# A change to a kernel

A Trainium2 kernel in raw Bass. Each change is traced through the code before it is run; then its result is given, and at the end why.

## The inputs

From the reference program:

~~~python
kernel_name = 'mk_seq_postln_d1_jaxref_r8_3904c6'
_drawn_inputs = setup_inputs
def setup_inputs(seed: int=0):
    np.random.seed(seed)
    _w = jnp.asarray
    def _L0_attn_setup():
        import jax, jax.numpy as jnp
        import numpy as np
        D_MODEL, N_HEADS, BATCH, SEQ = (128, 16, 2, 256)
        def get_freqs(seq, n_dim):
            inv_freq = 1.0 / 10000.0 ** (jnp.arange(0, n_dim, 2, dtype=jnp.float32) / n_dim)
            pos = jnp.arange(seq, dtype=jnp.float32)
            return pos[:, None] * inv_freq[None, :]
        def rope(x, freq):
            cos = jnp.cos(freq)[None, :, None, :]
            sin = jnp.sin(freq)[None, :, None, :]
            x1, x2 = (x[..., ::2], x[..., 1::2])
            r1 = x1 * cos - x2 * sin
            r2 = x1 * sin + x2 * cos
            return jnp.stack([r1, r2], axis=-1).reshape(x.shape)
        key = jax.random.key(seed)
        ks = jax.random.split(key, 5)
        w_scale = 0.01
        return {'x': jax.random.normal(ks[0], (BATCH, SEQ, D_MODEL), dtype=jnp.float32), 'qw': jax.random.normal(ks[1], (D_MODEL, D_MODEL), dtype=jnp.float32) * w_scale, 'kw': jax.random.normal(ks[2], (D_MODEL, D_MODEL), dtype=jnp.float32) * w_scale, 'vw': jax.random.normal(ks[3], (D_MODEL, D_MODEL), dtype=jnp.float32) * w_scale, 'ow': jax.random.normal(ks[4], (D_MODEL, D_MODEL), dtype=jnp.float32) * w_scale}
    _L0_attn_in = _L0_attn_setup()
    def _L0_ffn_setup():
        import jax, jax.numpy as jnp
        import numpy as np
        B, S, D, F, E, K = (4, 256, 128, 512, 4, 2)
        key = jax.random.key(seed)
        k = jax.random.split(key, 6)
        x = jax.random.normal(k[0], (B, S, D), jnp.float32)
        router_w = jax.random.normal(k[1], (D, E), jnp.float32) * D ** (-0.5)
        router_b = jnp.zeros((E,), jnp.float32)
        w1 = jax.random.normal(k[2], (E, D, F), jnp.float32) * 0.02
        w3 = jax.random.normal(k[3], (E, D, F), jnp.float32) * 0.02
        w2 = jax.random.normal(k[4], (E, F, D), jnp.float32) * 0.02
        return {'x': x, 'router_w': router_w, 'router_b': router_b, 'w1': w1, 'w3': w3, 'w2': w2}
    _L0_ffn_in = _L0_ffn_setup()
    _d = {'L0_attn_x': _L0_attn_in['x'], 'L0_attn_qw': _L0_attn_in['qw'], 'L0_attn_kw': _L0_attn_in['kw'], 'L0_attn_vw': _L0_attn_in['vw'], 'L0_attn_ow': _L0_attn_in['ow'], 'L0_ffn_router_w': _L0_ffn_in['router_w'], 'L0_ffn_router_b': _L0_ffn_in['router_b'], 'L0_ffn_w1': _L0_ffn_in['w1'], 'L0_ffn_w3': _L0_ffn_in['w3'], 'L0_ffn_w2': _L0_ffn_in['w2']}
    _x0 = _d['L0_attn_x']
    _d['L0_attn_x'] = jax.random.normal(jax.random.fold_in(jax.random.key(seed), 1), (2, 1024, 128), dtype=_x0.dtype)
    del _x0
    return _d
def setup_inputs(seed=0):
    import zlib
    import numpy as np
    out = dict(_drawn_inputs(seed))
    spreads = {'L0_ffn_router_b': (0.0, 0.8)}
    factors = {'L0_attn_qw': 8.0,
     'L0_attn_kw': 8.0,
     'L0_attn_vw': 8.0,
     'L0_attn_ow': 8.0,
     'L0_ffn_router_w': 8.0,
     'L0_ffn_w1': 6.408,
     'L0_ffn_w3': 6.392,
     'L0_ffn_w2': 6.372}
    for name, (base, spread) in spreads.items():
        noise = np.random.default_rng([zlib.crc32(name.encode()), seed]).standard_normal(out[name].shape)
        drawn = base * np.exp(spread * noise) if base else spread * noise
        out[name] = jnp.asarray(drawn.astype(out[name].dtype))
    for name, factor in factors.items():
        out[name] = (out[name] * factor).astype(out[name].dtype)
    return out
~~~

## The kernel

This version passes the check below. Parts that the changes do not touch are left out, as marked.

~~~python
from contextlib import ExitStack
import numpy as np
import concourse.bass as bass
from concourse import mybir
F32 = mybir.dt.float32
F32R = mybir.dt.float32r
BF16 = mybir.dt.bfloat16
ALU = mybir.AluOpType
ACT = mybir.ActivationFunctionType
AX = mybir.AxisListType
P = 128
B, S, D = 2, 1024, 128
H = 16
DH = D // H
E, F = 4, 512
T = B * S
EPS = 1e-5
GH = 4
QD = P // GH
NG = H // GH
GROUPS = B * NG
CH = 512
NC = S // CH
CHUNKS = T // CH
TI = CH // P
NPR = 2
HR = P // NPR
# ... lines 28 to 38 left out
FT = F // P
UNITS = E * FT
# ... lines 41 to 49 left out
T_UNITS = [(c, kt, h) for c, kt in T_TILES for h in range(GH // t_heads(c, kt))]
T_END = [sum(u[:2] in T_TILES[:t + 1] for u in T_UNITS) for t in range(len(T_TILES))]
NS = len(S_UNITS)
NT = len(T_UNITS)
# ... lines 54 to 60 left out
C_STEPS = 16
C_AT = [2 + 16 * r // 14 for r in range(C_STEPS)]
PROJ_FIRST = 4
# ... lines 64 to 73 left out
E_LAST = 3
WARM = (CH - QB, CH - QB, P)
RES_FROM = 2
def stage_plan(with_s, with_t):
# ... lines 78 to 104 left out
    for x, ((c, kt, h), ahead) in enumerate(t_units):
        at = T_UNITS.index((c, kt, h)) + NT * ahead
        plan.append(("T", c, kt, h, ahead))
        if not with_s and at in C_AT:
# ... lines 109 to 130 left out
def steady_plan(order, done=0):
    s_units, small = iter(S_UNITS), iter([("MROWS", NC - 1), ("MROWS", 0)])
    t_units = iter([(*u, 0) for u in T_UNITS[T_END[done]:]] + [(*u, 1) for u in T_UNITS[:T_END[0]]])
    tiles, use, plan = iter(T_TILES[done + 1 if done else 0:]), iter(range(len(order))), []
    for letter in order:
        if letter == "s":
            plan.append(("S", *next(s_units)))
        if letter == "t":
            plan.append(("T", *next(t_units)))
# ... lines 140 to 146 left out
    return plan + [("END",)]
PROLOGUE = stage_plan(True, False)
STEADY = steady_plan(STEADY_ORDER)
assert [sum(x[0] == k for x in STEADY) for k in ("S", "T", "PV", "MROWS")] == [NS, NT, NPV, 2]
FIRST = steady_plan(FIRST_ORDER, done=TI - 1)
LAST = stage_plan(False, True)
STAGES = [PROLOGUE, FIRST] + [STEADY] * (GROUPS - 2) + [LAST]
JOBS = [(s, step) for s, plan in enumerate(STAGES) for step in plan if step[0] in ("S", "MROWS")]
JOB = {x: i for i, x in enumerate(JOBS)}
NJOBS = len(JOBS)
LAST_JOBS = sum(s < GROUPS for s, _ in JOBS)
def last_score(s, c):
    return JOB[s, ("S", *S_UNITS[sum(SEG_S[:c + 1]) - 1])]
PIECE = 3 * E * F // (GROUPS - 2)
# ... lines 161 to 176 stand in the diff
    ctx = ExitStack()
    with ctx:
        def sb(name, shape, dt=F32):
            return ctx.enter_context(nc.sbuf_tensor(name, shape, dt))
        def sem(name):
            return ctx.enter_context(nc.semaphore(name))
# ... lines 183 to 189 left out
        def halves(ch, e):
            parts = 2 if (ch, e) == (CHUNKS - 1, E - 1) else 1
            return [slice(k * CH // parts, (k + 1) * CH // parts) for k in range(parts)]
        def ring(s, step):
            return small_bank if s == GROUPS else job_bank[JOB[s, step] % SB]
        q_dram = nc.dram_tensor("q_scratch", (B * H * DH, PRODUCTS, S), BF16).ap()
# ... lines 196 to 201 stand in the diff
        tri = sb("tri", [P, 2, E * E])
        wqk = sb("wqk", [P, 4, D])
        wv, wo = sb("wv", [P, D]), sb("wo", [P, D])
        rw, rb = sb("rw", [P, E]), sb("rb", [P, E])
        xT = sb("xT", [P, T])
        x_res = sb("x_res", [P, T // P, D])
        w_raw = sb("w_raw", [P, PIECE])
        w_hi, w_lo = sb("w_hi", [P, 3 * E * F], F32R), sb("w_lo", [P, 3 * E * F], F32R)
        by_sb = sb("by_sb", [P, 2, 2, CH])
        by_cos, by_sin = by_sb[:, 0, :, :], by_sb[:, 1, :, :]
        roped = sb("roped", [P, 2, CH])
        q_flat = [sb(f"q_op{u}", [P, NPR * S], F32R) for u in range(2)]
        q_op = [flat[:, :].bitcast(BF16).rearrange("p (c k i q) -> p c k i q", c=NC, i=2, q=QB) for flat in q_flat]
        k_flat = [sb(f"k_op{u}", [P, NPR * S // 2], F32R) for u in range(2)]
        k_op = [flat[:, :].bitcast(BF16).rearrange("p (r t) -> p r t", r=NPR) for flat in k_flat]
        v_op = [sb(f"v_op{u}", [P, KT, GH, QD]) for u in range(2)]
        num = sb("num", [P, PB, GH, CH])
        early = num[:, 0:PB - 1, :, :].rearrange("p i h t -> p (i h t)").bitcast(BF16)\
            .rearrange("p (n r t) -> p n r t", n=2 * CHUNKS, r=PARTS)
# ... lines 221 to 224 left out
        def rope_part(n, r):
            if n < 2 * NC:
# ... lines 227 to 229 left out
            return late_turn[n - PROJ_FIRST][1].bitcast(BF16)[:, r * CH:(r + 1) * CH]
        maxima = sb("maxima", [P, 2, NPR, S // QB])
        neg_max, rest = sb("neg_max", [P, NPR, NB]), sb("rest", [P, NPR, NB])
# ... lines 233 to 239 stand in the diff
        x1_hi = [q_flat[0][:, ch * CH:(ch + 1) * CH] for ch in range(CHUNKS)]
        x1_lo = [k_flat[ch // 2][:, ch % 2 * CH:(ch % 2 + 1) * CH] for ch in range(CHUNKS)]
        stats, y_stats = (sb(n, [P, TI, 6]) for n in ("stats", "y_stats"))
        mv, y_mv = (sb(n, [P, TI, 2]) for n in ("mv", "y_mv"))
        veps, rstd, y_veps, y_rstd = (sb(n, [P, TI]) for n in ("veps", "rstd", "y_veps", "y_rstd"))
        minus_half = sb("minus_half", [P, TI])
        logits = sb("logits", [P, TI, E])
        gt, ge = sb("gt", [P, TI, E, E]), sb("ge", [P, TI, E, E])
        rank, chosen = sb("rank", [P, TI, E]), sb("chosen", [P, TI, E])
        top, gate_w, second = sb("top", [P, TI]), sb("gate_w", [P, TI, E]), sb("second", [P, TI])
        gates, gates_t = sb("gates", [P, E, TI]), sb("gates_t", [E * TI, P])
        hid_hi, hid_lo = q_flat[1][:, :].rearrange("p (n t) -> p n t", n=HB), sb("hid_lo", [P, HB, CH], F32R)
# ... lines 252 to 255 left out
        ld_v, ld_res, ld_small = (sem(n) for n in ("ld_v", "ld_res", "ld_small"))
        ld_proj = [sem(f"ld_proj_{x}") for x in "qk"]
        ld_tab = [sem(f"ld_tab{c}") for c in range(NC)]
        ld_x = [sem(f"ld_x{ch}") for ch in range(CHUNKS)]
        ld_w = sem("ld_w")
        zeros_stored = sem("zeros_stored")
        ops_filled = sem("ops_filled")
        q_loaded = [[sem(f"q_loaded{u}{c}") for c in range(NC)] for u in range(2)]
        k_loaded = [[sem(f"k_loaded{u}{c}") for c in range(NC)] for u in range(2)]
        v_laid = [sem(f"v_laid{u}") for u in range(2)]
        rot_ready, proj_ready, turned, roped_ready, rest_ready = (sem(n) for n in (
            "rot_ready", "proj_ready", "turned", "roped_ready", "rest_ready"))
        part_ready = [sem(f"part_ready{r}") for r in range(PARTS)]
        late_turned, late_step, late_ready = sem("late_turned"), sem("late_step"), sem("late_ready")
        parts_stored = [[sem(f"parts_stored{i}{x}") for x in "qk"] for i in range(CHUNKS)]
        v_proj, v_cleared, v_copied = (sem(n) for n in ("v_proj", "v_cleared", "v_copied"))
        job_ready, job_read = sem("job_ready"), sem("job_read")
# ... lines 273 to 278 stand in the diff
        w_split, w_hi_done, causal_cleared = sem("w_split"), sem("w_hi_done"), sem("causal_cleared")
        c_mg, c_mgs, c_y, c_var, c_rstd, c_x1, c_x1t, c_hi, c_log, c_lo, c_tanh, c_top = (
            sem(n) for n in ("c_mg", "c_mgs", "c_y", "c_var", "c_rstd", "c_x1", "c_x1t",
                             "c_hi", "c_log", "c_lo", "c_tanh", "c_top"))
        g_turned, g_copied, g_stored = sem("g_turned"), sem("g_copied"), sem("g_stored")
        g_loaded = [[sem(f"g_loaded{i}{e}") for e in range(E)] for i in range(2)]
        c_done, c_x1s = sem("c_done"), sem("c_x1s")
        f_ab, f_silu, f_hid, f_hi, f_lo, f_eo, f_tr, f_y = (sem(n) for n in (
            "f_ab", "f_silu", "f_hid", "f_hi", "f_lo", "f_eo", "f_tr", "f_y"))
        f_w2 = sem("f_w2")
        c_step, f_step = sem("c_step"), sem("f_step")
        f_var, f_rstd, f_z = sem("f_var"), sem("f_rstd"), sem("f_z")
        out_stored = sem("out_stored")
# ... lines 292 to 295 left out
        def load_q(eng, n, u, c):
            for h in range(GH):
                pr, i = divmod(h, 2)
                at = (n * GH + h) * DH
                eng.dma_start(q_op[u][i * HR:i * HR + KROWS, c, pr * NB:(pr + 1) * NB, i, :],
                              q_dram[at:at + DH, :, c * CH:(c + 1) * CH].rearrange("d r t -> (d r) t"))\
# ... lines 302 to 305 left out
        def load_k(eng, n, u, c):
            cols = slice(c * CH, (c + 1) * CH)
            by_pair = k_dram[n * GH * DH:(n + 1) * GH * DH, :, cols].rearrange("(p i d) r t -> i (d r) p t", p=NPR, i=2)
# ... lines 309 to 312 left out
        def _(sp):
            sp.dma_start(wqk[:, 0, :], qw).then_inc(ld_proj[0], 16)
            sp.dma_start(xT[0:P // 2, 0:CH], x_feat[0:P // 2, 0:CH]).then_inc(ld_x[0], 16)
            for ch in range(1, CHUNKS):
                sp.dma_start(xT[:, ch * CH:(ch + 1) * CH], x_feat[:, ch * CH:(ch + 1) * CH]).then_inc(ld_x[ch], 16)
# ... lines 318 to 322 left out
            for dst, src in ((ident[:, :], ident_d), (causal[:, CH - QB:CH], mask_d)):
                sp.dma_start(dst, src).then_inc(ld_small, 16)
# ... lines 325 to 347 left out
            for n in range(2, 2 * NC):
# ... lines 349 to 367 left out
            for dst, src in ((wo[:, :], ow), (rw[:, :], router_w),
                             (tri[:, :, :], tri_d), (rb[:, :], router_b.partition_broadcast(P))):
                sp.dma_start(dst, src).then_inc(ld_small, 16)
            def gather_heads(n):
# ... lines 372 to 381 stand in the diff
                for step in plan:
                    if step[0] == "MROWS":
                        send_rows(s, step, u if step[1] == 0 else v)
# ... lines 385 to 390 stand in the diff
                        if s + 1 == NG:
                            for ch in range(NC, CHUNKS):
# ... lines 393 to 395 left out
                        if s == 2:
                            for block_n in range(PROJ_FIRST, 2 * CHUNKS):
                                store(block_n)
                    if step == ("T", 1, TI, 0, 0):
                        sp.wait_ge(t_ready, NT * n + T_END[2 * TI - 1])
                        load_k(sp, s + 1, v, 0)
                        sp.wait_ge(w_split, 1 + n)
# ... lines 403 to 408 stand in the diff
                        load_k(sp, s + 1, v, 1)
            def spread_gates(ch):
# ... lines 411 to 413 left out
                for e in range(E):
                    sp.dma_start(gate_rows[ch % 2][:, e, :], g_dram[ch, e, :].partition_broadcast(P))\
# ... lines 416 to 421 stand in the diff
                sp.dma_start(out[ch * CH:ch * CH + tiles * P, :].rearrange("(t p) d -> p t d", p=P), z_sb[:, 0:tiles, :])\
                    .then_inc(out_stored, 16)
            for s in range(1, GROUPS + 1):
                stage(STAGES[s], s, s % 2, load=s < GROUPS - 1)
            for ch in range(0, CHUNKS):
# ... lines 427 to 430 left out
            store_out(CHUNKS - 1)
            sp.wait_ge(out_stored, 16 * (CHUNKS + 1) + 16)
        @block.gpsimd
        def _(pool):
# ... lines 435 to 442 left out
            def late_block(k):
                n, r = PROJ_FIRST + k // LATE_STEPS, k % LATE_STEPS
                at = n - PROJ_FIRST
                cols = slice(n // 2 % NC * CH, (n // 2 % NC + 1) * CH)
                by_cos, by_sin = late_turn[at]
                if r == 0:
                    pool.wait_ge(late_turned, at + 1)
                    ins = pool.tensor_tensor(by_cos, by_cos, cos_sb[:, cols], ALU.mult)
# ... lines 451 to 471 left out
            def lay_v(g, b, u):
                pool.tensor_copy(v_op[u][:, :, :, 0:DH],
                                 v_tok[:, bass.ds(b * KT, KT), bass.ds(g * GH * DH, GH * DH)]
                                 .rearrange("p k (h d) -> p k h d", h=GH)).then_inc(v_laid[u], 1)
# ... lines 476 to 492 left out
            def stage(plan, n, u, split=False):
                done = 0
                for step in plan:
# ... lines 496 to 511 left out
                    if kt >= TI * c and h + 1 == GH // t_heads(c, kt):
# ... lines 513 to 516 left out
                        pool.affine_select(out=tile, in_=tile, compare_op=ALU.is_ge, fill=0.0, base=0,
                                           pattern=[[0, GH], [1, P]], channel_multiplier=-1)\
                            .then_inc(masked, 1)
                    if split and step == ("T", 1, 0, 1, 0):
# ... lines 521 to 526 left out
            pool.wait_ge(v_copied, NC)
            lay_v(0, 0, 0)
            stage(PROLOGUE, -1, 0)
            for n in range(GROUPS - 1):
                stage(STAGES[n + 1], n, 1 - n % 2, split=n > 0)
            def between(ch, r, first=False):
                if r == 3:
                    pool.wait_ge(c_var, ch + 1)
                    pool.tensor_tensor(rstd[:, :], veps[:, :], minus_half[:, :], ALU.pow).then_inc(c_rstd, 1)
            def experts(ch, n):
                if 1 <= n <= UNITS and not (ch == CHUNKS - 1 and n == UNITS):
# ... lines 538 to 542 left out
                if n == RSTD_STEP:
                    pool.wait_ge(f_var, ch + 1)
                    pool.tensor_tensor(y_rstd[:, :], y_veps[:, :], minus_half[:, :], ALU.pow).then_inc(f_rstd, 1)
            pool.wait_ge(ops_filled, 5)
# ... lines 547 to 560 stand in the diff
        @block.scalar
        def _(act):
            act.dma_start(wqk[:, 2, :], kw).then_inc(ld_proj[1], 16)
            act.dma_start(xT[P // 2:P, 0:CH], x_feat[P // 2:P, 0:CH]).then_inc(ld_x[0], 16)
# ... lines 565 to 583 left out
            def copy_turns(n):
                act.wait_ge(proj_ready, n + 1)
                pair, at = 3 + 2 * (n % 2), n - PROJ_FIRST
                act.activation(late_turn[at][0], bank[pair][:, :], ACT.Copy)
                act.activation(late_turn[at][1], bank[pair + 1][:, :], ACT.Copy).then_inc(late_turned, 1)
# ... lines 589 to 606 left out
            for ch in range(NC):
# ... lines 608 to 610 left out
            def stage(plan, n, split=False):
                scale = float(DH) ** -0.5
                for step in plan:
                    if split and step == ("T", 1, 0, 0, 0):
# ... lines 615 to 617 left out
                    if step[0] == "T":
# ... lines 619 to 629 left out
                                       ACT.Exp, scale=scale).then_inc(t_exped, 1)
                    if step[0] == "OCOPY":
                        _, c, ahead = step
# ... lines 633 to 639 stand in the diff
                            if ch == 0:
                                for stored in parts_stored[NC]:
                                    act.wait_ge(stored, PARTS * 16)
# ... lines 643 to 645 left out
                    if step[0] == "C" and step[1] == 12:
                        between(0, 0, 0, step[1])
                    if step[0] == "E":
                        experts_hi(0, step[1])
                        experts_silu(0, step[1])
            for n in range(-1, GROUPS - 1):
                stage(STAGES[n + 1], n, split=n > 0)
            def between(ch, b, c, r):
                turns = bank[7]
                if r == 7:
                    act.wait_ge(c_x1t, 1 + ch + 1)
                    act.activation(x1_hi[ch], turns[:, :], ACT.Copy).then_inc(c_hi, 1)
                if r == 8:
                    act.wait_ge(c_log, 1 + ch)
                    act.wait_ge(c_lo, 1 + ch + 1)
                    act.wait_ge(f_y, (ch - 1) * E + 1)
                    act.activation(x1_tw[:, :], turns[:, :], ACT.Copy).then_inc(c_x1s, 1)
                if r == 12:
                    act.wait_ge(c_top, 1 + ch + 1)
                    act.wait_ge(c_done, ch * 2 + 1)
                    act.activation(gate_w[:, :, :], logits[:, :, :], ACT.Tanh).then_inc(c_tanh, 1)
            def experts_hi(ch, n):
                if 1 <= n <= UNITS:
                    m = n - 1
                    act.wait_ge(f_hid, ch * UNITS + m + 1 + 2)
                    act.wait_ge(f_w2, ch * UNITS + m + 1)
                    act.activation(hid_hi[:, m % HB, :], hid[:, m % HB, :], ACT.Copy).then_inc(f_hi, 1)
            def experts_silu(ch, n):
                if n < UNITS:
                    act.wait_ge(f_ab, ch * UNITS + n + 1)
                    act.wait_ge(f_hid, ch * UNITS + n + 1)
# ... lines 677 to 695 stand in the diff
                for n in range(HEAD, HEAD + UNITS):
                    both(n, i)
            for n in range(HEAD, Z_STEP + 1):
                experts_hi(CHUNKS - 1, n)
                experts_silu(CHUNKS - 1, n)
            act.wait_ge(f_z, 1 + CHUNKS + 1)
            act.dma_start(out[T - CH // 2:T, :].rearrange("(t p) d -> p t d", p=P), z_sb[:, TI // 2:TI, :])\
                .then_inc(out_stored, 16)
        @block.vector
        def _(dve):
# ... lines 706 to 708 left out
            steps = [0]
            def step_done(ins, looped=None):
                steps[0] += 1
                ins.then_inc(dve_step, 1)
                dve.wait_ge(dve_step, steps[0])
# ... lines 714 to 720 left out
            for u in range(2):
                dve.memset(v_op[u][:, :, :, DH:2 * DH], 1.0).then_inc(v_cleared, 1)
# ... lines 723 to 726 left out
            def turns_of(n):
# ... lines 728 to 735 left out
                dve.tensor_tensor(by_cos[:, n % 2, :], bank[pair][:, :], cos_sb[:, cols], ALU.mult)
                dve.tensor_tensor(by_sin[:, n % 2, :], bank[pair + 1][:, :], sin_sb[:, cols], ALU.mult)\
# ... lines 738 to 757 left out
            sum_of_turns(2)
            turns_of(3)
            first_rest(2)
# ... lines 761 to 768 stand in the diff
                        width = s_width(j, half)
                        if s > 0 and c not in seen:
                            seen.add(c)
                            dve.wait_ge(max_split, NC * (s - 1) + c + 1)
                        job = JOB[s, step]
                        dve.wait_ge(job_ready, job + 1)
                        for i, pr in enumerate(prs):
                            at = slice(i * width, (i + 1) * width)
                            if half == c:
                                if j == 0 and i == 0 and plan is PROLOGUE:
                                    dve.wait_ge(ld_small, 16 * 2)
                                ins = dve.tensor_tensor_reduce(
                                    masked_s[job % SB][:, at], ring(s, step)[:, at], causal[:, CH - width:CH],
                                    1.0, LOWEST, ALU.add, ALU.max, maxima[:, half, pr, j:j + 1])
                            else:
                                ins = dve.tensor_reduce(maxima[:, half, pr, j:j + 1], ring(s, step)[:, at],
# ... lines 785 to 794 left out
                        dve.tensor_copy(max_rows[c][:, :], ring(s, step)[0:NPR * PARTS * NB, 0:P]).then_inc(job_read, 1)
                    if step[0] == "C":
# ... lines 797 to 802 stand in the diff
                for i in range(TI):
                    dve.bn_stats(stats[:, i, :], src(i)).then_inc(step_sem, 1)
# ... lines 805 to 810 left out
            def normalise(src, dst, done_sem, mv, rstd, tiles=range(TI)):
                for i in tiles:
                    ins = dve.tensor_scalar(dst(i), src(i), mv[:, i, 0:1], rstd[:, i:i + 1], ALU.subtract, ALU.mult)
                ins.then_inc(done_sem, 1)
            def between(ch, r, first=False):
# ... lines 816 to 819 left out
                    dve.wait_ge(c_step, ch * C_CHAIN + k)
                k = 1 + 2 * TI
# ... lines 822 to 832 stand in the diff
                                           x_res[:, bass.ds(ch * TI, TI), :].rearrange("p i d -> p (i d)"), ALU.add), 1)
                if r == 2:
# ... lines 835 to 848 left out
                a = logits[:, :, :].unsqueeze(2).broadcast_to([P, TI, E, E])
                z = logits[:, :, :].unsqueeze(3).broadcast_to([P, TI, E, E])
                upper = tri[:, 0:1, :].broadcast_to([P, TI, E * E])
                lower = tri[:, 1:2, :].broadcast_to([P, TI, E * E])
# ... lines 853 to 857 left out
                if r == 9:
                    dve.wait_ge(c_log, 1 + ch + 1)
                    then(dve.tensor_tensor(logits[:, :, :], turns[:, 0:TI * E].rearrange("p (i e) -> p i e", i=TI),
                                           rb[:, :].unsqueeze(1).broadcast_to([P, TI, E]), ALU.add), k + 1)
# ... lines 862 to 869 left out
                if r == 11:
# ... lines 871 to 875 left out
                    dve.scalar_tensor_tensor(logits[:, :, :], second[:, :].unsqueeze(2).broadcast_to([P, TI, E]), -0.5,
                                             logits[:, :, :], ALU.mult, ALU.add).then_inc(c_top, 1)
                if r == 13:
                    dve.wait_ge(c_tanh, ch + 1)
                    dve.tensor_scalar(gate_w[:, :, :], gate_w[:, :, :], 0.5, 0.5, ALU.mult, ALU.add)\
# ... lines 881 to 883 left out
                    dve.tensor_tensor(gates[:, :, :].rearrange("p e t -> p t e"), gate_w[:, :, :], chosen[:, :, :],
                                      ALU.mult).then_inc(c_done, 1)
# ... lines 886 to 889 left out
            def experts(ch, n):
                if n < UNITS:
                    dve.wait_ge(f_silu, ch * UNITS + n + 1)
                    dve.wait_ge(f_lo, ch * UNITS + n + 1)
                    dve.tensor_tensor(hid[:, n % HB, :], bank[2 * (n % 2) + 1][:, :], silu_sb[:, n % 2, :],
                                      ALU.mult).then_inc(f_hid, 1)
                if ch == CHUNKS - 1 and n == UNITS:
# ... lines 897 to 902 left out
                if n >= EO_STEP and (n - EO_STEP) % FT == 0 and n < EO_STEP + UNITS:
                    e = (n - EO_STEP) // FT
                    if e == 0:
                        dve.wait_ge(c_x1s, ch + 1)
                    dve.wait_ge(g_loaded[ch % 2][e], 16 * (ch // 2 + 1))
                    dve.wait_ge(f_w2, ch * UNITS + FT * (e + 1) + HB)
# ... lines 909 to 926 stand in the diff
                    dve.wait_ge(out_stored, ch * 16 + 16)
                    dve.wait_ge(f_rstd, ch + 1)
                    for k, half in enumerate(halves(ch, E - 1)):
                        normalise(lambda i: bank[6 + k][:, i * D:(i + 1) * D], lambda i: z_sb[:, i, :], f_z,
                                  y_mv, y_rstd, range(half.start // P, half.stop // P))
            dve.wait_ge(ld_small, 16 * 6)
            dve.wait_ge(ld_res, 16 * CHUNKS)
# ... lines 934 to 947 stand in the diff
        @block.tensor
        def _(pe):
# ... lines 950 to 954 left out
            def project(n):
# ... lines 956 to 962 left out
                for turn in range(2):
                    if ch == 0:
                        pe.wait_ge(rot_ready if turn else ld_proj[is_k], is_k + 1 if turn else 16)
                    ins = pe.matmul(bank[3 + 2 * (n % 2) + turn][:, :], wqk[:, 2 * is_k + turn, :],
                                    xT[:, ch * CH:(ch + 1) * CH], start=True, stop=True)
                ins.then_inc(proj_ready, 1)
            def project_v(ch):
# ... lines 970 to 974 left out
                for i in range(TI):
                    ins = pe.matmul(bank[2][:, i * D:(i + 1) * D],
                                    xT[:, ch * CH + i * P:ch * CH + (i + 1) * P], wv[:, :], start=True, stop=True)
# ... lines 978 to 987 left out
            def stage(plan, s, u, turn_u):
# ... lines 989 to 995 left out
                for step in plan:
# ... lines 997 to 1011 left out
                    if plan is PROLOGUE and step == ("T", 0, 0, 0, 1):
                        pe.wait_ge(v_copied, CHUNKS)
                        pe.wait_ge(late_turned, 2 * CHUNKS - PROJ_FIRST)
                    if step[0] == "T":
# ... lines 1016 to 1023 left out
                        for pr in range(h, h + each):
                            for i in range(2):
                                rows = slice(i * HR, (i + 1) * HR)
# ... lines 1027 to 1032 left out
                    if step[0] == "PV":
# ... lines 1034 to 1038 left out
                        if kt == 0:
                            pe.wait_ge(o_copied, 1 + NC * g + c)
                        pe.wait_ge(t_exped, TB + NT * g + T_END[t])
                        if kt >= TI * c:
                            pe.wait_ge(masked, NC * TI * g + kt + 1)
# ... lines 1044 to 1048 left out
                    if step[0] == "MROWS":
# ... lines 1050 to 1053 left out
                        pe.wait_ge(max_split, NC * g + c + 1)
                        pe.wait_ge(job_read, JOB[s, step] + (SB if s == GROUPS else 1))
# ... lines 1056 to 1067 left out
            def between(ch, r, first=False):
                turns = bank[0] if first else bank[7]
                if r == 14:
                    pe.wait_ge(c_done, 1 + 2 * ch + 2)
                    pe.wait_ge(job_read, SB + NJOBS)
                    pe.transpose(bank[7][0:E * TI, 0:P], gates[:, :, :].rearrange("p e t -> p (e t)"), ident[:, :])\
                        .then_inc(g_turned, 1)
                if r == 1:
                    pe.wait_ge(c_mgs, ch + 1)
                    pe.wait_ge(g_copied, ch)
                    pe.wait_ge(c_top, 1 + ch)
                    for i in range(TI):
                        ins = pe.matmul(turns[:, i * D:(i + 1) * D], mg_t[:, i * P:(i + 1) * P], wo[:, :],
                                        start=True, stop=True)
                    ins.then_inc(c_y, 1)
                if r == 6:
                    pe.wait_ge(c_x1, 1 + ch + 1)
                    for i in range(TI):
                        ins = pe.transpose(turns[:, i * P:(i + 1) * P], x1_w[:, i * P:(i + 1) * P], ident[:, :])
                    ins.then_inc(c_x1t, 1)
                if r == 8:
                    pe.wait_ge(c_x1s, ch + 1)
                    for i in range(TI):
                        ins = pe.matmul(turns[:, i * E:(i + 1) * E], x1_tw[:, i * P:(i + 1) * P], rw[:, :],
                                        start=True, stop=True)
                    ins.then_inc(c_log, 1)
            def experts(ch, n):
                if n < UNITS:
# ... lines 1096 to 1098 left out
                    for w in range(2):
                        at = slice(w * E * F + n * P, w * E * F + (n + 1) * P)
                        for k, (ws, xs) in enumerate(((w_hi, x1_hi), (w_hi, x1_lo), (w_lo, x1_hi))):
                            ins = pe.matmul(bank[2 * (n % 2) + w][:, :], ws[:, at], xs[ch],
                                            start=k == 0, stop=k == 2)
                    ins.then_inc(f_ab, 1)
                if W2_LAG <= n < UNITS + W2_LAG:
                    m = n - W2_LAG
                    e, f = divmod(m, FT)
# ... lines 1108 to 1110 left out
                    at = slice(2 * E * F + m * P, 2 * E * F + (m + 1) * P)
                    for k, (ws, hs) in enumerate(((w_hi, hid_hi), (w_lo, hid_hi), (w_hi, hid_lo))):
                        if k == 2:
                            pe.wait_ge(f_lo, ch * UNITS + m + 1 + HB)
                        ins = pe.matmul(bank[4 + e % 2][:, :], ws[:, at], hs[:, m % HB, :],
                                        start=f == 0 and k == 0, stop=f == FT - 1 and k == 2)
                    ins.then_inc(f_w2, 1)
                if n == TR_STEP:
                    pe.wait_ge(f_z, ch + 1)
                    if ch == CHUNKS - 1:
                        pe.wait_ge(g_copied, CHUNKS)
                    for k, half in enumerate(halves(ch, E - 1)):
# ... lines 1123 to 1127 left out
            pe.wait_ge(w_split, 1 + GROUPS - 2)
            pe.wait_ge(ld_small, 16 * 6)
            stage(LAST, GROUPS, 0, 0)
# ... lines 1131 to 1144 stand in the diff
def kernel(**inputs):
    import concourse.bacc as bacc
    from concourse.bass_utils import run_bass_kernel_spmd
    x = np.ascontiguousarray(inputs["L0_attn_x"])
    tokens = x.reshape(T, D)
    w1 = inputs["L0_ffn_w1"].transpose(1, 0, 2).reshape(D, E * F)
    w3 = inputs["L0_ffn_w3"].transpose(1, 0, 2).reshape(D, E * F)
    w2 = inputs["L0_ffn_w2"].reshape(E * FT, P, D).transpose(1, 0, 2).reshape(P, E * F)
    inv_freq = np.float32(1.0) / np.float32(10000.0) ** (np.arange(0, DH, 2, dtype=np.float32) / np.float32(DH))
    freq = (np.arange(S, dtype=np.float32)[:, None] * inv_freq[None, :]).astype(np.float32)
    row = (np.arange(D) % DH) // 2
    arrays = {
        "x_tok": tokens, "x_feat": np.ascontiguousarray(tokens.T),
# ... lines 1158 to 1160 left out
        "cos_t": np.cos(freq).T[row], "sin_t": np.sin(freq).T[row],
        "ident": np.eye(P, dtype=np.float32),
        "mask": np.where(np.arange(QB)[None, :] > (np.arange(P) % QB)[:, None], np.float32(MASKED), np.float32(0)),
        "tri": np.broadcast_to(np.stack([np.triu(np.ones((E, E), np.float32), 1).ravel(),
                                         np.tril(np.ones((E, E), np.float32), -1).ravel()]), (P, 2, E * E)),
    }
    arrays = {n: np.ascontiguousarray(a) for n, a in arrays.items()}
    nc = bacc.Bacc("TRN2", target_bir_lowering=False, num_devices=1)
    args = [nc.dram_tensor(f"in_{n}", a.shape, mybir.dt.from_np(a.dtype), kind="ExternalInput").ap()
            for n, a in arrays.items()]
    out = nc.dram_tensor("out_tokens", (T, D), F32, kind="ExternalOutput").ap()
    transformer_block(nc, *args, out)
    r = run_bass_kernel_spmd(nc, [{f"in_{n}": a for n, a in arrays.items()}], core_ids=[0])
    return r.results[0]["out_tokens"].reshape(B, S, D)
~~~

## The check

Each version is built for the chip and then run in the instruction-level simulator with its race detector on. The run must end, and the outputs must be finite and agree with the reference within bounds. A version can fail by a data race, a semaphore race, a deadlock, NaN or inf, wrong values, a read of memory that it has not written, or a refusal by the build. The simulator fills memory that was never written with NaN and refuses most reads of bytes that still belong to an earlier tile.

## Change 1, to the kernel above

~~~diff
--- before.py
+++ after.py
@@ -161,16 +161,21 @@
 assert NPV % PB == 0
 W2_LAG = 3
 EO_STEP = FT - 1 + W2_LAG
-TR_STEP = EO_STEP + UNITS - FT + 1
-STAT_STEP = TR_STEP + 1
-VAR_STEP = RSTD_STEP = STAT_STEP + 1
-Z_STEP = VAR_STEP + 1
+TR_STEP = EO_STEP + UNITS - FT + 3
+STAT_STEP = TR_STEP
+VAR_STEP = STAT_STEP + 2
+RSTD_STEP = VAR_STEP + 1
+Z_STEP = RSTD_STEP + 1
+RDEN_STEP = 9
 HEAD = Z_STEP + 1 - UNITS
-NEXT_AT = E_LAST
-def next_steps(n, i):
-    r = n - NEXT_AT
-    return [(i + 1 + r // UNITS, r % UNITS)] if i + 1 + r // UNITS < CHUNKS else []
-assert C_STEPS <= UNITS and EO_STEP + UNITS >= Z_STEP
+PE_NEXT = {1: 3, 6: 10, 8: 13, 14: 18}
+DVE_NEXT = {0: 1, 1: 3, 2: 4, 3: 5, 5: 8, 7: 11, 9: 13, 10: 14, 11: 15, 13: 17, 14: 18}
+ACT_NEXT = {7: 11, 8: 12, 12: 16}
+POOL_NEXT = {3: 6}
+def next_steps(n, i, table):
+    at = i * UNITS + n
+    return [(ch, r) for ch in range(1, CHUNKS) for r, step in table.items() if (ch - 1) * UNITS + step == at]
+assert C_STEPS <= UNITS and STAT_STEP < EO_STEP + 1 + UNITS
 def transformer_block(nc, x_tok, x_feat, qw, kw, vw, ow, router_w, router_b, w_all,
                       cos_t, sin_t, ident_d, mask_d, tri_d, out):
     nc.disable_value_cache = True
@@ -196,6 +201,8 @@
         k_dram = nc.dram_tensor("k_scratch", (B * H * DH, PRODUCTS, S), BF16).ap()
         z_dram = nc.dram_tensor("zeros", (PARTS, S), BF16).ap()
         g_dram = nc.dram_tensor("gate_scratch", (CHUNKS, E, CH), F32).ap()
+        den_dram = nc.dram_tensor("den_scratch", (B, H, S), F32).ap()
+        rden_dram = nc.dram_tensor("rden_scratch", (B, H, S), F32).ap()
         turns_sb = sb("turns_sb", [P, 2, S])
         cos_sb, sin_sb = turns_sb[:, 0, :], turns_sb[:, 1, :]
         ident, ident_b = sb("ident", [P, P]), sb("ident_b", [P, P], BF16)
@@ -233,7 +240,7 @@
         max_part = [sb(f"max_part{c}", [P, PARTS, NPR, NB], BF16) for c in range(NC)]
         max_rows = [sb(f"max_rows{c}", [NPR * PARTS * NB, P], BF16) for c in range(NC)]
         o_sb = [sb(f"o_sb{i}", [P, S]) for i in range(2)]
-        o_all, den_all = xT, sb("den_all", [P, T])
+        o_all, rden_all, den_sb = xT, sb("rden_all", [P, T]), sb("den_sb", [P, B, P])
         v_tok = sb("v_tok", [P, T // P, D])
         mg_t, x1_w, x1_tw, resid = (sb(n, [P, CH]) for n in ("mg_t", "x1_w", "x1_tw", "resid"))
         causal, masked_s = resid, (x1_tw, mg_t, x1_w)
@@ -273,6 +280,8 @@
         t_ready, t_exped = sem("t_ready"), sem("t_exped")
         masked, pv_done, o_copied = sem("masked"), sem("pv_done"), sem("o_copied")
         heads_in = [[sem(f"heads_in{b}{i}") for i in range(2)] for b in range(B)]
+        den_stored, den_loaded, den_turned, rden_stored, rden_loaded = ([sem(f"{n}{b}") for b in range(B)] for n in (
+            "den_stored", "den_loaded", "den_turned", "rden_stored", "rden_loaded"))
         max_split, max_joined, split_step, ident_cast = sem("max_split"), sem("max_joined"), sem("split_step"), sem("ident_cast")
         rows_loaded = [sem(f"rows_loaded{c}") for c in range(NC)]
         dve_step = sem("dve_step")
@@ -372,10 +381,22 @@
                 b, g = divmod(n, NG)
                 sp.wait_ge(o_copied, 1 + NC * (n + 1))
                 for h in range(GH):
-                    for k, dst in enumerate((o_all, den_all)):
-                        at, rows = g * QD + h * DH, h * QD + k * DH
-                        sp.dma_start(dst[at:at + DH, b * S:(b + 1) * S], o_sb[n % 2][rows:rows + DH, :])\
-                            .then_inc(heads_in[b][n % 2], 16)
+                    at = g * QD + h * DH
+                    sp.dma_start(o_all[at:at + DH, b * S:(b + 1) * S], o_sb[n % 2][h * QD:h * QD + DH, :])\
+                        .then_inc(heads_in[b][n % 2], 16)
+                sp.dma_start(den_dram[b, g * GH:(g + 1) * GH, :], o_sb[n % 2][DH:P:QD, :]).then_inc(den_stored[b], 16)
+            def load_den(b):
+                sp.wait_ge(den_stored[b], 16 * NG)
+                sp.dma_start(den_sb[:, b, :], den_dram[b, :, :].rearrange("h (k t) -> (h k) t", t=P))\
+                    .then_inc(den_loaded[b], 16)
+            def store_rden(b):
+                sp.wait_ge(den_turned[b], 1)
+                sp.dma_start(rden_dram[b, :, :].rearrange("h (k t) -> (h k) t", t=P), den_sb[:, b, :])\
+                    .then_inc(rden_stored[b], 16)
+            def spread_rden(b):
+                sp.wait_ge(rden_stored[b], 16)
+                sp.dma_start(rden_all[:, b * S:(b + 1) * S], rden_dram[b, :, :].unsqueeze(1).broadcast_to([H, DH, S]))\
+                    .then_inc(rden_loaded[b], 16)
             def stage(plan, s, u, load=False):
                 n = s - 1
                 v = 1 - u
@@ -385,6 +406,10 @@
                     if not load:
                         if step == ("T", 1, TI, 0, 0):
                             gather_heads(n - 1)
+                            if s == GROUPS - 1:
+                                store_rden(0)
+                        if step == ("END",) and s == GROUPS - 1:
+                            spread_rden(0)
                         continue
                     if step == ("T", 1, 0, 0, 0):
                         sp.wait_ge(t_ready, NT * n + SEG_T[0])
@@ -403,6 +428,8 @@
                         sp.dma_start(w_raw[:, :], w_all[:, bass.ds(n * PIECE, PIECE)]).then_inc(ld_w, 16)
                         if n > 0:
                             gather_heads(n - 1)
+                        if n == NG + 1:
+                            load_den(0)
                     if step == ("END",):
                         sp.wait_ge(t_ready, NT * n + NT)
                         load_q(sp, s + 1, v, 1)
@@ -416,6 +443,9 @@
                         .then_inc(g_loaded[ch % 2][e], 16)
                 if ch == 0:
                     gather_heads(GROUPS - 1)
+                    load_den(B - 1)
+                    store_rden(B - 1)
+                    spread_rden(B - 1)
             def store_out(ch):
                 tiles = TI // 2 if ch == CHUNKS - 1 else TI
                 sp.wait_ge(f_z, 1 + ch + 1)
@@ -547,14 +577,14 @@
             stage(LAST, GROUPS - 1, 0)
             for n in range(E_LAST, HEAD):
                 experts(0, n)
-                for step in next_steps(n, 0):
+                for step in next_steps(n, 0, POOL_NEXT):
                     between(*step)
             for i in range(0, CHUNKS - 1):
                 for n in range(HEAD, HEAD + UNITS):
                     if n >= UNITS:
                         experts(i + 1, n - UNITS)
                     experts(i, n)
-                    for step in next_steps(n, i):
+                    for step in next_steps(n, i, POOL_NEXT):
                         between(*step)
             for n in range(HEAD, Z_STEP + 1):
                 experts(CHUNKS - 1, n)
@@ -633,7 +663,8 @@
                         act.wait_ge(pv_done, PB + NPV * (n + ahead) + (TI if c == 0 else NPV))
                         g = n + ahead
                         if g > 1 and c == 0:
-                            act.wait_ge(heads_in[(g - 2) // NG][g % 2], 16 * 2 * GH * ((g - 2) % NG // 2 + 1))
+                            act.wait_ge(heads_in[(g - 2) // NG][g % 2], 16 * GH * ((g - 2) % NG // 2 + 1))
+                            act.wait_ge(den_stored[(g - 2) // NG], 16 * ((g - 2) % NG + 1))
                         act.activation(o_sb[g % 2][:, c * CH:(c + 1) * CH], o_bank[:, :], ACT.Copy).then_inc(o_copied, 1)
                         if RES_FROM <= n < RES_FROM + CHUNKS and c == 0:
                             ch = n - RES_FROM
@@ -677,19 +708,14 @@
                     act.activation(silu_sb[:, n % 2, :], bank[2 * (n % 2)][:, :], ACT.Silu).then_inc(f_silu, 1)
             stage(LAST, GROUPS - 1)
             def both(n, i):
-                steps = next_steps(n, i)
-                for ch, r in steps:
-                    if r == 1:
-                        between(ch, ch // NC, ch % NC, r)
-                experts_hi(i, n)
                 if n >= UNITS:
                     experts_hi(i + 1, n - UNITS)
-                for ch, r in steps:
-                    if r != 1:
-                        between(ch, ch // NC, ch % NC, r)
+                experts_hi(i, n)
                 experts_silu(i, n)
                 if n >= UNITS:
                     experts_silu(i + 1, n - UNITS)
+                for ch, r in next_steps(n, i, ACT_NEXT):
+                    between(ch, ch // NC, ch % NC, r)
             for n in range(E_LAST, HEAD):
                 both(n, 0)
             for i in range(0, CHUNKS - 1):
@@ -761,8 +787,13 @@
             sum_of_turns(3)
             third_part(2)
             first_rest(3)
+            def turn_den(b):
+                dve.wait_ge(den_loaded[b], 16)
+                dve.reciprocal(den_sb[:, b, :], den_sb[:, b, :]).then_inc(den_turned[b], 1)
             def stage(plan, s):
                 seen, done = set(), 0
+                if s == GROUPS - 1:
+                    turn_den(0)
                 for step in plan:
                     if step[0] == "S":
                         _, c, prs, j, half = step
@@ -797,6 +828,8 @@
                         between(0, step[1], first=True)
                     if step[0] == "E":
                         experts(0, step[1])
+                        for next_step in next_steps(step[1], 0, DVE_NEXT):
+                            between(*next_step)
             for s in range(GROUPS):
                 stage(STAGES[s], s)
             def statistics(src, step_sem):
@@ -822,11 +855,10 @@
                 if r == 0:
                     b, at = ch // NC, slice(ch * CH, (ch + 1) * CH)
                     for i in range(2):
-                        dve.wait_ge(heads_in[b][i], 16 * GH * NG)
+                        dve.wait_ge(heads_in[b][i], 16 * GH * (NG // 2))
+                    dve.wait_ge(rden_loaded[b], 16)
                     dve.wait_ge(c_y, 1 + ch)
-                    dve.reciprocal(den_all[:, at], den_all[:, at]).then_inc(c_mg, 1)
-                    dve.wait_ge(c_mg, ch + 1)
-                    dve.tensor_tensor(mg_t[:, :], o_all[:, at], den_all[:, at], ALU.mult).then_inc(c_mgs, 1)
+                    dve.tensor_tensor(mg_t[:, :], o_all[:, at], rden_all[:, at], ALU.mult).then_inc(c_mgs, 1)
                 if r == 1:
                     dve.wait_ge(c_y, 1 + ch + 1)
                     then(dve.tensor_tensor(resid[:, :], turns[:, :],
@@ -909,18 +941,22 @@
                     for k, half in enumerate(halves(ch, e)):
                         dve.tensor_tensor(gated[:, e % 2, half], bank[4 + e % 2][:, half], gate_rows[ch % 2][:, e, half],
                                           ALU.mult).then_inc(f_eo, 1)
+                if n > EO_STEP and (n - EO_STEP) % FT == 1 and n < EO_STEP + 1 + UNITS:
+                    e = (n - EO_STEP) // FT
                     for k, half in enumerate(halves(ch, e)):
                         dve.wait_ge(f_eo, 2 + ch * E + e + 1 + k)
                         if e > 0:
                             dve.wait_ge(f_y, ch * E + e)
                         dve.tensor_tensor(sum_t[:, half], gated[:, e % 2, half], (sum_t if e else x1_tw)[:, half],
                                           ALU.add).then_inc(f_y, 1)
-                if n == STAT_STEP:
-                    for i in range(TI):
+                if n in (STAT_STEP, STAT_STEP + 1):
+                    for i in range(TI // 2 * (n - STAT_STEP), TI // 2 * (n - STAT_STEP + 1)):
                         k = i * P // halves(ch, E - 1)[0].stop
                         if i * P == halves(ch, E - 1)[k].start:
                             dve.wait_ge(f_tr, ch + 1 + k)
                         dve.bn_stats(y_stats[:, i, :], bank[6 + k][:, i * D:(i + 1) * D]).then_inc(f_step, 1)
+                if (ch, n) == (0, RDEN_STEP):
+                    turn_den(B - 1)
                 if n == VAR_STEP:
                     variance(f_step, ch * (2 * TI), f_var, y_stats, y_mv, y_veps)
                 if n == Z_STEP:
@@ -934,14 +970,14 @@
             stage(LAST, GROUPS)
             for n in range(E_LAST, HEAD):
                 experts(0, n)
-                for step in next_steps(n, 0):
+                for step in next_steps(n, 0, DVE_NEXT):
                     between(*step)
             for i in range(0, CHUNKS - 1):
                 for n in range(HEAD, HEAD + UNITS):
                     if n >= UNITS:
                         experts(i + 1, n - UNITS)
                     experts(i, n)
-                    for step in next_steps(n, i):
+                    for step in next_steps(n, i, DVE_NEXT):
                         between(*step)
             for n in range(HEAD, Z_STEP + 1):
                 experts(CHUNKS - 1, n)
@@ -1131,14 +1167,14 @@
             pe.wait_ge(job_read, SB + NJOBS)
             for n in range(E_LAST, HEAD):
                 experts(0, n)
-                for step in next_steps(n, 0):
+                for step in next_steps(n, 0, PE_NEXT):
                     between(*step)
             for i in range(0, CHUNKS - 1):
                 for n in range(HEAD, HEAD + UNITS):
                     if n >= UNITS:
                         experts(i + 1, n - UNITS)
                     experts(i, n)
-                    for step in next_steps(n, i):
+                    for step in next_steps(n, i, PE_NEXT):
                         between(*step)
             for n in range(HEAD, Z_STEP + 1):
                 experts(CHUNKS - 1, n)
~~~

### Trace

1. The diff in order.
 - Constants: `TR_STEP`, `STAT_STEP`, `VAR_STEP`, `RSTD_STEP`, `Z_STEP` move, and per-engine tables replace one shared offset.
 - DRAM: `den_dram` and `rden_dram` are added.
 - SBUF: `den_all` becomes `rden_all`, and `den_sb` [P, B, P] is new.
 - Semaphores: `den_stored`, `den_loaded`, `den_turned`, `rden_stored`, `rden_loaded`, one per b.
 - SP: `gather_heads` sends head rows to `o_all` and one denominator row per head to `den_dram`; load, store and spread helpers are added at several points.
 - Pool, DVE and PE loops take their tables.
 - ACT: `OCOPY` waits on `heads_in` with halved counts and on `den_stored`; `both` is reordered.
 - DVE: `turn_den`, `between` inside E steps, `r == 0` without its reciprocal, f_y one step after f_eo, statistics over two steps.

2. Constants: FT=4, UNITS=16, EO_STEP=6. TR=21, STAT=21, VAR=23, RSTD=24, Z=25, HEAD=10. The assert is 21 < 23. The loops cover `at` 3..9, then 10..25, 26..41, 42..57. Chunk 1 uses at 1..18, chunk 2 17..34, chunk 3 33..50. Only DVE has an entry below 3 (`0: 1`), and the added call under `step[0] == "E"` issues it. No step is lost.

3. Could the tables deadlock? For one chunk: DVE 0 at 1, PE 1 at 3, DVE 1 at 3, DVE 2 and 3 at 4 and 5, Pool 3 at 6, DVE 5 at 8, PE 6 at 10, ACT 7 and DVE 7 at 11, ACT 8 at 12, PE 8 and DVE 9 at 13, DVE 10 and 11 at 14 and 15, ACT 12 at 16, DVE 13 at 17, PE 14 and DVE 14 at 18. Each producer is at the same or an earlier step than its consumer. Where equal, both engines run `experts` first. ACT 8 waits `f_y >= (ch - 1) * E + 1`, which DVE gives at n=7 of the previous chunk, before 12. No cycle appears. DVE branches in omitted lines cannot be checked against the table.

4. Expert sums: f_eo at n=6,10,14,18 and f_y at 7,11,15,19, e=0..3. Is `sum_t` overwritten too early? Chunk i+1 writes it at its n=7, loop n=23. DVE waited for f_tr at n=21 in program order, so PE's read is over. PE's transpose at 21 follows the last f_y at 19. `y_stats` fills TI/2 at 21 and TI/2 at 22; `variance` follows at 23, so f_step keeps its 2·TI per chunk. ACT's reordered `experts_hi` calls never both act: chunk i ends at n=16 and i+1 begins at 17. These places close.

5. Denominator data: `o_sb[...][DH:P:QD, :]` takes partitions 8, 40, 72, 104, the first ones-rows of each head, filled by `memset(v_op[...DH:2 * DH], 1.0)`. `den_sb` gets 16·8=128 partitions of 128 values. `rden_all` rows g·32+h·8+d repeat head 4g+h, matching `o_all`. The partition step is in dim 0, from which the DGE takes the partition by the Trainium skill's DMA page. Differing source and destination ranks are already used by `load_q`. SBUF grows by 1 KiB; the total cannot be formed.

6. Timing for b=0: `load_den(0)` runs at n=5 after gather 4 and waits 16·4, all its increments. DVE's `turn_den(0)` opens stage 7; SP's `store_rden(0)` and `spread_rden(0)` follow in stage 7. Nothing SP visibly waits for before `load_den(0)` needs DVE stage 7. For b=1, gather 7 and `load_den` precede DVE step 9, then the spread precedes chunk 2's use at 17. Each read has its own semaphore. `mg_t` reuse is held by `c_y >= 1 + ch`. No hang or unwritten read.

7. `heads_in`: per b and parity two groups of 4 DMAs, 16·8=128 = `16 * GH * (NG // 2)`. For OCOPY of g, group g-2 is the last group sent on that parity semaphore; the next is group g itself, which `gather_heads(g)` sends only after o_copied counts g. So that wait has one set of possible increments.

8. `den_stored[b]` has no parity. ACT before OCOPY (g, c=0): `act.wait_ge(den_stored[(g - 2) // NG], 16 * ((g - 2) % NG + 1))`. Can group g-1's DMA already be counting? `gather_heads(g-1)` waits only `o_copied >= 1 + NC * g`, which is OCOPY (g-1, 1) done, and this comes before OCOPY (g, 0) on ACT.

9. Middle trip, steady stages: SP calls gather g-1 in stage n=g after `t_ready` and `w_split` waits. Whether those imply OCOPY (g, 0) depends on the omitted plan order, so they neither close nor convict.

10. Last trip, LAST, s=8, n=7: `load` is false, so at `("T", 1, TI, 0, 0)` SP calls `gather_heads(6)` with only its `o_copied >= 15` wait. ACT before OCOPY (7, 0) waits `den_stored[1] >= 16 * 2 = 32`: group 4 gives 16, group 5 should give the second 16. Group 6 shares b=1 and the same semaphore, and `o_copied >= 15` is reached by OCOPY (6, 1), before ACT's wait. Does SP know that group 5 landed before sending group 6? Between them it waits `den_turned[0]`, `rden_stored[0]`, and whatever MROWS needs; the printed ones concern b=0. `heads_in[1][1]` covers group 5's head rows, not its den DMA.

11. Does queue order rescue it? Both den DMAs are issued by SP. The Trainium skill's DMA page says completion is not FIFO per issuing engine, and that two in-flight DMAs sharing one semaphore can fill an earlier wait's count. So the detector likely takes 32 as group 4's 16 plus a mixture from 5 and 6. The same shape occurs in stage 7 with `den_stored[1] >= 16` and groups 4 and 5, subject to omitted `send_rows` waits. The split of `heads_in` by parity avoids just this on the neighbouring wait.

12. Weighing: table order, sum reuse, shapes and denominator spread close. The open item is the `den_stored` wait, met by increments from two unordered DMAs of consecutive groups. It is a semaphore race. The remaining doubt is an ordering through omitted lines. The forecast is a semaphore race.

Verdict before the run: it fails with a semaphore race (chance of passing: 23 in 100).

### Result

The version failed with a semaphore race.

~~~text
SemaphoreRace: Activation (I-1555) waits for semaphore $158 den_stored1 >= 32, which can be met by SP (I-361) (incremented it to 32) and also by SP (I-374) (incremented it to 48): on hardware the wait may pass after either.
~~~

## Trying a fix

Steps 8, 10 and 11 found it: Activation's `den_stored1 >= 32` counts group 5, I-361, but SP's group 6, I-374, can supply increments early and reaches 48. The repair needs counts split by group parity, so that the next possible sender waits for this OCOPY.

~~~diff
--- before.py
+++ after.py
@@ -281,6 +281,7 @@
         masked, pv_done, o_copied = sem("masked"), sem("pv_done"), sem("o_copied")
         heads_in = [[sem(f"heads_in{b}{i}") for i in range(2)] for b in range(B)]
-        den_stored, den_loaded, den_turned, rden_stored, rden_loaded = ([sem(f"{n}{b}") for b in range(B)] for n in (
-            "den_stored", "den_loaded", "den_turned", "rden_stored", "rden_loaded"))
+        den_stored = [[sem(f"den_stored{b}{i}") for i in range(2)] for b in range(B)]
+        den_loaded, den_turned, rden_stored, rden_loaded = ([sem(f"{n}{b}") for b in range(B)] for n in (
+            "den_loaded", "den_turned", "rden_stored", "rden_loaded"))
         max_split, max_joined, split_step, ident_cast = sem("max_split"), sem("max_joined"), sem("split_step"), sem("ident_cast")
         rows_loaded = [sem(f"rows_loaded{c}") for c in range(NC)]
@@ -385,7 +386,9 @@
                     sp.dma_start(o_all[at:at + DH, b * S:(b + 1) * S], o_sb[n % 2][h * QD:h * QD + DH, :])\
                         .then_inc(heads_in[b][n % 2], 16)
-                sp.dma_start(den_dram[b, g * GH:(g + 1) * GH, :], o_sb[n % 2][DH:P:QD, :]).then_inc(den_stored[b], 16)
+                sp.dma_start(den_dram[b, g * GH:(g + 1) * GH, :], o_sb[n % 2][DH:P:QD, :])\
+                    .then_inc(den_stored[b][n % 2], 16)
             def load_den(b):
-                sp.wait_ge(den_stored[b], 16 * NG)
+                for i in range(2):
+                    sp.wait_ge(den_stored[b][i], 16 * (NG // 2))
                 sp.dma_start(den_sb[:, b, :], den_dram[b, :, :].rearrange("h (k t) -> (h k) t", t=P))\
                     .then_inc(den_loaded[b], 16)
@@ -665,5 +668,5 @@
                         if g > 1 and c == 0:
                             act.wait_ge(heads_in[(g - 2) // NG][g % 2], 16 * GH * ((g - 2) % NG // 2 + 1))
-                            act.wait_ge(den_stored[(g - 2) // NG], 16 * ((g - 2) % NG + 1))
+                            act.wait_ge(den_stored[(g - 2) // NG][g % 2], 16 * ((g - 2) % NG // 2 + 1))
                         act.activation(o_sb[g % 2][:, c * CH:(c + 1) * CH], o_bank[:, :], ACT.Copy).then_inc(o_copied, 1)
                         if RES_FROM <= n < RES_FROM + CHUNKS and c == 0:
~~~

Each semaphore now counts two groups of one `b` and parity. Activation waits for 16 or 32, and a later group of that parity cannot be sent before its OCOPY finishes. `load_den` waits for 32 on both, all their increments. Two more semaphores are needed; the total cannot be formed, but the number 158 suggests room. The main risk is a second race or ordering fault in the shifted step tables that this one hid. Chance of passing: 80 in 100.

The patched version passed the check.

The run confirms that splitting `den_stored` by `n % 2` removes the reported race, that the build takes two more semaphores, and that no second fault shows in the shifted tables; it was not run on a chip. The patch cures the fault, as the next group on each semaphore is sent only after the OCOPY that waits. It gives up no overlap of the change. The other `den_stored` wait, in `load_den`, already counted all the increments of its semaphore; it is only rewritten for the two semaphores, 32 on each.

## Why change 1 failed

The rule comes from the message, and the Trainium skill's DMA page agrees: two DMAs in flight on one semaphore can fill an earlier wait's count, and one queue does not order completions. Before the change both transfers of each head in a group went to `heads_in[b][n % 2]`, already split by parity.

The trace in hindsight. The trace's forecast was right, with the right cause. Steps 8 and 10 decided it: `o_copied >= 15` and the wait for 32 recount correctly (1 + 2·7; 16·2).

Step 11's second place, "`den_stored[1] >= 16` and groups 4 and 5", is not in the message and rests on omitted `send_rows` and plan lines; the parity split covers it as well. Step 9 left the other steady stages open for the same reason. Step 7's "the next is group g itself" does not hold for g = 4 and 5: there the wait is on a semaphore of b = 0, while group g goes to b = 1, so no later group raises the waited semaphore; the step's conclusion stands. The patched version keeps the step tables, sum reuse and denominator spread, so the check settles those closings of steps 3 to 6 in the simulator only.

To carry over. When a change adds a DMA from a double-buffered tile, check whether the next buffer's DMA can raise the same semaphore before the wait that frees the first. If that DMA is ordered neither after this wait nor after the completion that the wait counts, either add such an order or give the two DMAs separate semaphores, for example one per slot as the neighbouring one has.
